# A change to a kernel

A Trainium2 kernel in raw Bass. Each change is traced through the code before it is run; then its result is given, and at the end why.

## The inputs

From the reference program:

~~~python
kernel_name = 'mk_seq_postln_d2_jaxref_r8_320b33'
~~~

The reference program's inputs, by name, type and shape:

~~~text
L0_attn_x: float32 [1, 2048, 128]
L0_attn_wq: float32 [128, 1024]
L0_attn_wk_down: float32 [128, 64]
L0_attn_wv_down: float32 [128, 64]
L0_attn_wk_up: float32 [32, 128]
L0_attn_wv_up: float32 [32, 128]
L0_attn_wo: float32 [1024, 128]
L0_ffn_w_gate: float32 [352, 128]
L0_ffn_w_up: float32 [352, 128]
L0_ffn_w_down: float32 [128, 352]
L1_attn_Wq: float32 [128, 128]
L1_attn_bq: float32 [128]
L1_attn_Wk: float32 [32, 128]
L1_attn_bk: float32 [32]
L1_attn_Wv: float32 [32, 128]
L1_attn_bv: float32 [32]
L1_attn_Wo: float32 [128, 128]
L1_attn_bo: float32 [128]
L1_ffn_gate_w: float32 [128, 8]
L1_ffn_gate_b: float32 [8]
L1_ffn_expert_w: float32 [8, 128, 128]
L1_ffn_expert_b: float32 [8, 128]
~~~

## The kernel

This version passes the check below. Parts that the changes do not touch are left out, as marked.

~~~python
import numpy as np
import concourse.bass as bass
from concourse import mybir
from contextlib import ExitStack
P = 128
T = 2048
D = 128
NT = T // P
QC = 512
NC = T // QC
QT = QC // P
HG = 4
LAT = 32
SHIFT = 3 * LAT
KR = SHIFT + 1
G0, G1 = 2, 4
HD0, HD1 = 128, 8
FF = 352
FB = 16
NE = 8
EPS = 1e-5
NEG = -1e30
VW0, VW1 = 64, 32
EXPONENT = 0x7f800000
NS = 4
NP_RING = 8
QUANT_STAGES = 11
CONST_W = 4 * P + 12
def constants():
    c = np.zeros((P, CONST_W), np.float32)
    i = np.arange(P)
    c[:, 0:P] = np.eye(P)
    c[:, P:2 * P] = np.where(i[:, None] > i[None, :], NEG, 0.0)
    c[:, 2 * P:3 * P] = np.where(i[None, :] > i[:, None], NEG, 0.0)
    for h in range(HG):
        c[:, 3 * P + h] = (i < SHIFT) & ((i % LAT) // HD1 == h)
    c[:, 3 * P + 4:3 * P + 8] = -0.5
    return c
def build(nc, A):
    f32, f32r, bf16, u32 = mybir.dt.float32, mybir.dt.float32r, mybir.dt.bfloat16, mybir.dt.uint32
    ACT, ALU, AX = mybir.ActivationFunctionType, mybir.AluOpType, mybir.AxisListType.X
    ctx = ExitStack()
    with ctx:
        def sb(name, shape, dt=f32):
            return ctx.enter_context(nc.sbuf_tensor(name, shape, dt))
        def flat(x):
            return x.rearrange("p q d -> p (q d)")
        def sem(name):
            return ctx.enter_context(nc.semaphore(name))
# ... lines 50 to 54 left out
        X = sb("X", [P, NT, D])
        XT = sb("XT", [P, T])
        KO0 = sb("KO0", [KR, G0, T], f32r)
        KO1 = sb("KO1", [KR, G1, T], f32r)
        QO = sb("QO", [KR, 3, HG, QC], f32r)
        QBUF = [QO[:, b, :, :] for b in range(3)] + [KO0[:, 0, :].rearrange("p (h q) -> p h q", h=HG)]
        QB = sb("QB", [SHIFT, QC], f32r)
        V0 = sb("V0", [P, NT, G0, VW0])
        V1 = sb("V1", [P, NT, G1, VW1])
        MP = sb("MP", [P, 4, HG, QT, NC])
        MS = sb("MS", [P, HG * QT])
        MR = sb("MR", [HG * QT, P], f32r)
        PR = sb("PR", [P, NP_RING, QC])
        OS = sb("OS", [P, 2, QC])
        OR = sb("OR", [P, QT, HG])
        ON = sb("ON", [P, QT, D])
        ONT = sb("ONT", [P, G0, QC])
        R = sb("R", [P, QT, D])
        ST = sb("ST", [P, QT, 6])
        MV = sb("MV", [P, QT, 2])
        VE = sb("VE", [P, QT])
        RS = sb("RS", [P, QT])
# ... lines 77 to 80 left out
        WQF = sb("WQF", [P, G0, P])
        WK3 = sb("WK3", [P, G0, SHIFT])
        WVO = sb("WVO", [P, G0, D])
# ... lines 84 to 86 left out
        WGT = sb("WGT", [P, FF])
        WUT = sb("WUT", [P, FF])
        WDT = sb("WDT", [P, 3, D])
        NQ = QT * FF
# ... lines 91 to 94 left out
        H = sb("H", [P, QT, FF])
        wq = flat(H[:, :, :])[:, 0:1024]
        wqT = qc[:, 0:1024].rearrange("p (h d) -> p h d", d=D)
        XQ = sb("XQ", [P, QT, D])
        XQT = sb("XQT", [P, QC])
        HQT = sb("HQT", [P, QT, 3, P])
# ... lines 101 to 116 left out
        ACC, GWT = XQ, HQT[0:NE, :, 0, :]
        TMP = [x[:, 0:NE * D].rearrange("p (e d) -> p e d", e=NE) for x in (qa, qc)]
        OUT = sb("OUT", [P, QT, D])
        UNUSED = sb("UNUSED", [P, 1])
        GL = sb("GL", [P, QT, NE])
        GP = sb("GP", [P, QT, NE])
        G2 = sb("G2", [P, QT, NE])
        GM = sb("GM", [P, QT, 1])
        GS = sb("GS", [P, QT, 1])
        GW = sb("GW", [P, QT, NE])
        ps = ctx.enter_context(nc.psum_tensor("ps", [P, 8, QC], f32))
        OUT_BANKS = (4, 5)
        SCORE_BANKS = (2, 3)
        ld = {n: sem("loaded_" + n) for n in ("x", "attn0", "ffn0", "attn1", "moe", "const")}
        side_full = sem("side_full")
        side_free = [sem(f"side_free{b}") for b in range(NS)]
        shifted = sem("shifted")
        ones_set = sem("ones_set")
        heads_copied = sem("heads_copied")
        made = sem("made")
        chain = sem("chain")
# ... lines 138 to 143 left out
        q_ready = sem("q_ready")
        var_ready = sem("var_ready")
        rstd_ready = sem("rstd_ready")
        logits_ready = sem("logits_ready")
        act_out = sem("act_out")
        summed = sem("summed")
# ... lines 150 to 154 left out
        def buffer_of(layer, it):
            return it % 3 if layer == 0 else it
        def queries(layer, c, g, it):
            return [("q1" if layer else "q0", g, c, buffer_of(layer, it))]
        def maxima(layer, c, g, it, chunks=None):
            top = c + 1 if layer == 0 else NC
            return [("max", layer, h, q, kc, c, g, buffer_of(layer, it)) for h in range(HG) for q in range(QT)
                    for kc in chunks or range(top)]
        def keys0(c):
            return [("xT", c)] + [("k0", g, c) for g in range(G0)] + [("v0", c)]
        def outs0(c, g):
            return [("out0", b, c, g) for b in range(2)]
        def gaps(text, steps):
            numbers = [int(n) for n in text.split()]
            assert len(numbers) == len(steps)
            return list(zip(numbers, steps))
        def quantised(name, *rest):
            return [(1, (name, *rest, stage)) for stage in range(QUANT_STAGES)]
        def attended0(c):
            return (gaps("4 3 4", [("on0", 1), ("y0", c), ("norm0", c)])
                    + quantised("quant_x", c, 0) + quantised("quant_x", c, 1)
                    + gaps("2 3 1 1 1 1 2 1 1 1", [("xq", c)] + [("gate", q) for q in range(QT)] + [("silu",)]
                           + [("up", q) for q in range(QT)]))
        def rest0(c):
            out = []
            for q in range(QT):
                h = quantised("quant_h", q)
                out += h[:3] + ([(0, ("hqT", q - 1))] if q else []) + h[3:]
            return out + gaps("3 3 4 2 3 1 1 1 1", [("hqT", QT - 1), ("down", c), ("norm1", c), ("x2T", c)]
                              + [("k1", g, c) for g in range(G1)] + [("v1", c)])
        def chunk1(c):
            return gaps("4 2 4 3 2 3 3 3 1 2 2 2 2 2 2 2 2 4 3",
                        [("on1", c), ("y1", c), ("norm2", c), ("x3T", c), ("logits", c), ("gate_exp",), ("gate_w",),
                         ("gwT", c), ("ebias", c)] + [("expert", q, e) for q in range(QT) for e in range(2)]
                        + [("stats", c), ("final", c)])
        fold = [("wqT", 0), ("wqT", 1), ("wupT",), ("fold_q",), ("fold_o",)]
        ffn_weights = (sum((quantised("quant_w", piece) for piece in range(5)), [])
                       + gaps("1 2 1 1", [("w1T",), ("wgT",), ("wuT",), ("wdT",)]))
        iters0 = [(c, g) for c in range(NC) for g in range(G0)]
        SCALE = (HD0 ** -0.5, HD1 ** -0.5)
        KO = (KO0, KO1)
        VO = (V0, V1)
        MADE = ("row_max", "quant_x", "quant_h", "norm1", "norm2", "gate_w")
        QUANTS = ("quant_x", "quant_h", "quant_w")
        BY_VECTOR = ("norm0", "quant_w", "stats", "final") + MADE
        BY_SCALAR = ("silu", "gate_exp")
        BANKLESS = BY_VECTOR + BY_SCALAR
        ON_ACT = ("xT", "wqT", "wupT", "fold_q", "fold_o", "v0", "wgT", "wuT", "wdT", "w1T", "on0", "on1", "xq",
                  "gate", "hqT", "x2T", "x3T", "gwT", "shift")
        def key_tiles(layer, c):
            return (c + 1) * QT if layer == 0 else NT
        def first_query(layer, c, kt):
            return max(0, kt - c * QT) * P if layer == 0 else 0
        def interleave(behind, many):
            total = sum(gap for gap, _ in behind)
            scale = min(1, len(many) / total) if behind else 1
            out, taken, at = [], 0, 0
            for gap, step in behind:
                at += gap * scale
                out += many[taken:int(at)] + [step]
                taken = int(at)
            return out + many[taken:]
        def iteration(layer, c, g, beside, behind, urgent, carry, it):
            slots = key_tiles(layer, c) * HG
            early, late = beside[:HG - 1], interleave(behind, beside[HG - 1:])
            for slot in range(slots):
                yield ("scores", layer, c, g, it, slot // HG, slot % HG)
                if slot < HG - 1:
                    yield from early[slot:slot + 1]
                elif slot == HG - 1:
                    yield from carry + urgent
                else:
                    n, m = len(late), slots - HG
                    yield from late[n * (slot - HG) // m:n * (slot - HG + 1) // m]
                    if slot % HG == HG - 1:
                        for h in range(HG):
                            yield ("products", layer, c, g, it, slot // HG - 1, h)
        def last_products(layer, c, g, it):
            return [("products", layer, c, g, it, key_tiles(layer, c) - 1, h) for h in range(HG)]
        def stream(part, with_queries=True):
            out, starts, at, before = [], [], 0, 0
            for entry in part:
                layer, c, g, it = entry[:4]
                todo = maxima(*entry)
                n = len(todo)
                asked = ((keys0(c) if layer == 0 and g == 0 else []) + queries(layer, c, g, it)) if with_queries else []
                lead = before / 2
                out += [(at - lead + 0.7 * lead * i / len(asked) - 0.1, s) for i, s in enumerate(asked)]
                out += [(at + i, s) for i, s in enumerate(todo)]
                if len(entry) == 4 or NC - 1 in entry[4]:
                    b = buffer_of(layer, it)
                    out += [(at + n - 0.5, ("row_max", layer, c, b)), (at + n + 2.5, ("shift", layer, c, b))]
                starts.append(at)
                at, before = at + n, n
            return sorted(out, key=lambda e: e[0]), starts, at
        def between(out, lo, hi):
            return [s for place, s in out if lo <= place < hi]
        def steps0():
            part = [(0, c, g, i) for i, (c, g) in enumerate(iters0)]
            work, starts, end = stream(part)
            cuts = [a + (b - a) * 3 // 8 for a, b in zip(starts[1:], starts[2:] + [end])] + [end + HG, end + HG]
            before = between(work, -1, cuts[0])
            yield from before[:1] + fold + before[1:]
            carry, outs, behind = [], [], ffn_weights
            cuts = cuts[:-1] + [end + HG]
            for i, (_, c, g, it) in enumerate(part):
                beside = between(work, cuts[i], cuts[i + 1]) if i < len(part) - 1 else []
                if i == len(part) - 1:
                    beside = queries(1, 0, 0, 0) + maxima(1, 0, 0, 0, range(NC - 2))
                yield from iteration(0, c, g, beside, behind, outs, carry, it)
                carry, outs = last_products(0, c, g, it), outs0(c, g)
                behind = attended0(c) if g == G0 - 1 else gaps("4", [("on0", 0)]) + (rest0(c - 1) if c else [])
            yield from carry + outs
            beside = queries(1, 0, 1, 1) + maxima(1, 0, 0, 0, [NC - 2]) + queries(1, 0, 2, 2)
            beside += maxima(1, 0, 1, 1, range(NC - 1)) + maxima(1, 0, 2, 2, range(NC - 1))
            yield from interleave(attended0(NC - 1) + rest0(NC - 1), beside)
            yield from between(stream([(1, 0, 0, 0, [NC - 1])], False)[0], -1, QC)
        def steps1(c, first, last):
            part = ([(1, c, g, g) for g in range(G1)] + ([] if last else [(1, c + 1, g, g) for g in range(2)]))
            n = len(maxima(*part[0]))
            if first:
                part = [(1, c, 1, 1, [NC - 1]), (1, c, 2, 2, [NC - 1])] + part[3:]
                work, starts, end = stream(part)
                work = [e for e in work if e[1][:3] not in (("q1", 1, c), ("q1", 2, c))]
                till = starts[4] + n * 3 // 8
                cuts = [i * till // G1 for i in range(G1 + 1)]
                cuts[0] = -1
            else:
                work, starts, end = stream(part)
                cuts = [n * (g + 1) + n * 3 // 8 for g in range(G1 + 1)]
                cuts = [min(cut, end + HG) for cut in cuts]
            carry = [] if first else last_products(1, c, G1 - 1, G1 - 1)
            for g in range(G1):
                outs = [("out1", g - 1)] if g else [] if first else [("out1", G1 - 1)]
                behind = [] if g or first else chunk1(c - 1)
                yield from iteration(1, c, g, between(work, cuts[g], cuts[g + 1]), behind, outs, carry, g)
                carry = last_products(1, c, g, g)
            if last:
                yield from carry + [("out1", G1 - 1)] + interleave(chunk1(c), [])
        def padded(steps):
            steps = list(steps)
            n = sum(is_side(s) for s in steps)
            return steps + [("pad",)] * (-n % NS)
        def is_side(step):
            return step[0] not in ("scores", "products") + BANKLESS
        def name_of(item):
            kind = item[0]
            if kind in ("k0", "k1", "on0", "out0", "hqT", "wqT"):
                return item[:2]
            return (kind, item[3]) if kind == "q0" else (kind,)
        def needs(step):
            kind = step[0]
            if kind == "max":
                _, layer, h, q, kc, c, g, b = step
                return [("q0", b), ("k0", g)] if layer == 0 else [("k1", g)]
            return {"fold_q": [("wqT", 0), ("wqT", 1), ("wupT",)], "fold_o": [("wupT",)],
                    "k0": [("xT",)], "v0": [("xT",)], "q0": [("xT",), ("fold_q",)],
                    "on0": [("out0", 0), ("out0", 1)], "on1": [("out1",)],
                    "y0": [("on0", 0), ("on0", 1), ("fold_o",)], "y1": [("on1",), ("w1T",)],
                    "gate": [("xq",), ("wgT",)], "up": [("wuT",)], "down": [("hqT", q) for q in range(QT)] + [("wdT",)],
                    "k1": [("x2T",), ("w1T",)], "v1": [("x2T",)], "q1": [("x2T",), ("w1T",)],
                    "logits": [("x3T",)], "ebias": [("gwT",)]}.get(kind, [])
        def is_made(step):
            return step[0] in MADE and not (step[0] in QUANTS and step[-1] < QUANT_STAGES - 1)
        def made_for(item):
            kind = item[0]
            return {"shift": ("row_max",), "xq": ("quant_x",), "hqT": ("quant_h", item[-1]), "x2T": ("norm1",), "x3T": ("norm2",),
                    "gwT": ("gate_w",)}.get(kind)
        def name_of_made(step):
            return step[:2] if step[0] == "quant_h" else step[:1]
        def is_zero(value):
            return isinstance(value, int) and value == 0
        class Count:
            def __init__(self, steps):
# ... lines 329 to 332 left out
                self.heads = sum(k in ("q0", "k0", "k1") for k in kinds)
                self.rstd = sum(k in ("y0", "down", "y1", "stats") for k in kinds)
                self.acts = sum(k in BY_SCALAR for k in kinds)
                self.logits = kinds.count("logits")
                self.outs = sum(k in ("out0", "out1") for k in kinds)
                self.groups = kinds.count("q0") + kinds.count("q1")
                self.bases = kinds.count("q1")
                self.shifts = kinds.count("shift")
                self.iterations = sum(s[0] == "scores" and s[5:] == (0, 0) for s in steps)
                self.tiles = sum(s[0] == "expert" and s[2] == 1 for s in steps)
                self.chunks = kinds.count("final")
            def plus(self, other, times=1):
                new = Count([])
                new.side = self.side + other.side * times
                new.made = self.made + other.made * times
                new.units = self.units + other.units * times
                new.heads = self.heads + other.heads * times
                new.rstd = self.rstd + other.rstd * times
                new.acts = self.acts + other.acts * times
                new.logits = self.logits + other.logits * times
                new.outs = self.outs + other.outs * times
                new.groups = self.groups + other.groups * times
                new.bases = self.bases + other.bases * times
                new.shifts = self.shifts + other.shifts * times
                new.iterations = self.iterations + other.iterations * times
                new.tiles = self.tiles + other.tiles * times
                new.chunks = self.chunks + other.chunks * times
                return new
# ... lines 361 to 365 left out
        def start_of(c):
            return n1.plus(loop_steps, c - 1)
        def parts(engine, walk):
            walk(part0, Count([]), 0)
            walk(first1, n0, 0)
            with engine.Fori(1, NC - 1) as c:
                walk(padded(steps1(c, False, False)), start_of(c), HG)
            walk(padded(steps1(NC - 1, False, True)), start_of(NC - 1), HG)
        @block.sync
        def _(sp):
# ... lines 376 to 390 left out
            for r in range(3):
                sp.dma_start(bq3[r * LAT:(r + 1) * LAT, :],
                             A["L1_attn_bq"].rearrange("(g r) -> r g", g=G1), allow_slow_non_contiguous=True).then_inc(ld["attn1"], 16)
                for j in range(HG):
                    sp.dma_start(bk3[r * LAT + j * HD1:r * LAT + (j + 1) * HD1, :],
                                 A["L1_attn_bk"].rearrange("(g r) -> r g", g=G1), allow_slow_non_contiguous=True).then_inc(ld["attn1"], 16)
            for dst, name, n in ((bv_b, "L1_attn_bv", LAT), (bo_b, "L1_attn_bo", D)):
                sp.dma_start(dst[:, :], A[name].rearrange("(a n) -> a n", a=1).broadcast_to([P, n])).then_inc(ld["attn1"], 16)
# ... lines 399 to 402 left out
            out_v = A["out"].rearrange("b (t p) d -> p (b t) d", p=P)
            def walk(steps, n, lag):
                k, chunks = 0, 0
                for step in steps:
                    if step[0] == "shift":
                        sp.wait_ge(side_free[k % NS], n.side // NS + k // NS + 2)
                        dst = QBUF[step[3]][SHIFT:KR, :, :].rearrange("o h (q p) -> o (h q) p", p=P)
                        sp.dma_start(dst.bitcast(f32), MR[:, :].bitcast(f32)).then_inc(shifted, 16)
                    elif step[0] == "final":
                        chunks += 1
                        sp.wait_ge(tile_out, n.chunks + chunks)
                        c = step[1]
                        to = out_v[:, c * QT:(c + 1) * QT, :] if isinstance(c, int) else out_v[:, bass.ds(c * QT, QT), :]
                        sp.dma_start(to, OUT[:, :, :]).then_inc(stored, 16)
                    k += is_side(step)
# ... lines 418 to 421 left out
        def _(pe):
# ... lines 423 to 554 left out
            def scores(step, n, u):
                _, layer, c, g, it, kt, h = step
                nb = SCORE_BANKS[layer]
                q0 = first_query(layer, c, kt)
                causal = layer == 0 and kt >= c * QT
                pe.wait_ge(exp_done, n.units + 4 + max(0, u + 1 - nb))
                dst = ps[:, 8 - nb + u % nb, :]
                m = nc.tensor.matmul(dst[:, q0:QC], KO[layer][:, g, kt * P:(kt + 1) * P], QBUF[buffer_of(layer, it)][:, h, q0:QC],
                                     start=True, stop=not causal)
                if causal:
                    m = nc.tensor.matmul(dst[:, q0:q0 + P], ident_b[:, :], mask_kq[:, :], start=False, stop=True)
                m.then_inc(score_full, 1)
# ... lines 567 to 579 left out
            def walk(steps, n, lag):
                k, u, p, made_here, outs, groups, its = 0, 0, -lag, 0, 0, 0, 0
                at, made_at = {}, {}
                if not is_zero(n.side):
                    for j in range(NS):
                        pe.wait_ge(side_free[j], n.side // NS + 1)
                for step in steps:
                    kind = step[0]
                    if is_made(step):
                        made_here += 1
                        made_at[name_of_made(step)] = made_here
                    if kind in BANKLESS:
                        continue
                    if kind == "products":
                        products(step, n, p, outs)
                        p += 1
                        continue
                    for name in needs(step):
                        if name in at:
                            j = at[name]
                            pe.wait_ge(side_free[j % NS], n.side // NS + j // NS + 2)
                            if kind == "max":
                                del at[name]
                    if kind == "scores":
                        if step[5:] == (0, 0):
                            if is_zero(n.units) and its == 0:
                                pe.wait_ge(ones_set, 1)
                            its += 1
                            pe.wait_ge(shifted, 16 * (n.iterations + its + 1))
                        scores(step, n, u)
                        u += 1
                        continue
                    if made_for(step) is not None:
                        pe.wait_ge(made, n.made + made_at[made_for(step)])
                    if kind in ("out0", "out1"):
                        outs += 1
                        pe.wait_ge(out_free, n.outs + outs)
                    if kind in ("q0", "q1"):
                        groups += 1
                        q_at[step[3]] = n.groups + groups
                    if kind == "max" and step[7] in q_at:
                        pe.wait_ge(q_ready, q_at.pop(step[7]))
                    if step == ("wqT", 0):
                        pe.wait_ge(ld["attn0"], 16 * 6)
                        pe.wait_ge(consts_set, 1)
                        pe.wait_ge(weights_ready, 1)
                    if kind == "w1T":
                        pe.wait_ge(ld["attn1"], N_ATTN1)
                        pe.wait_ge(ld["moe"], 64)
                    if kind == "wgT":
                        pe.wait_ge(weights_ready, 2)
                    side_item(step, n, k)
                    at[name_of(step)] = k
                    k += 1
# ... lines 634 to 637 left out
        def _(act):
            def copy(out, in_):
                return nc.scalar.activation(out, in_, ACT.Copy)
            def side_item(item, n, k, lag):
# ... lines 642 to 645 left out
                def full():
                    act.wait_ge(side_full, n.side + k + 1)
                if kind in ("out0", "out1"):
                    b = OUT_BANKS[item[1]] if kind == "out0" else OUT_BANKS[0]
                    if kind == "out1" or item[1] == 0:
                        act.wait_ge(pv_done, n.units + NP_RING - lag + pv_at[0])
                    copy(OS[:, item[1] % 2, :], ps[:, b, :]).then_inc(out_free, 1)
                if kind in ("q0", "k0", "k1"):
                    full()
                    if kind != "q0":
                        dst = KO[kind == "k1"][0:SHIFT, item[1], item[2] * QC:(item[2] + 1) * QC]
                    if kind == "q0":
                        for h in range(HG):
                            i = copy(QBUF[item[3]][0:LAT, h, :], bank[h * LAT:(h + 1) * LAT, :])
                    elif kind == "k1":
                        i = nc.scalar.activation(dst, bank[0:SHIFT, :], ACT.Identity, bias=bk3[:, item[1]:item[1] + 1])
                    else:
                        i = copy(dst, bank[0:SHIFT, :])
                    i.then_inc(heads_copied, 1)
                if kind not in ON_ACT:
                    return
                full()
                if kind == "xT" or kind == "x2T":
                    i = copy(XT[:, item[1] * QC:(item[1] + 1) * QC], bank)
                elif kind == "wqT":
                    i = copy(wqT[:, 4 * item[1]:4 * item[1] + 4, :], tiles)
                elif kind == "wupT":
                    i = copy(wupT[:, :, :], bank[:, 0:2 * LAT].rearrange("p (h d) -> p h d", d=LAT))
                elif kind == "fold_q":
# ... lines 675 to 687 left out
                elif kind == "w1T":
                    act.wait_ge(ld["attn1"], N_ATTN1)
                    copy(WO1T[:, :], bank[:, P:2 * P])
                    copy(WKV1T[:, :], bank[:, 2 * P:2 * P + 2 * LAT])
# ... lines 692 to 696 left out
                elif kind == "shift":
                    shifts_at[0] += 1
                    act.wait_ge(shifted, 16 * (n.shifts + shifts_at[0]))
                    i = copy(MR[:, :], bank[0:HG * QT, 0:P])
                elif kind in ("on0", "on1"):
# ... lines 702 to 706 left out
                elif kind == "hqT":
                    q = item[1]
                    copy(HQT[:, q, 0:2, :], bank[:, 0:2 * P].rearrange("p (j d) -> p j d", d=D))
                    i = copy(HQT[0:FF - 2 * P, q, 2, :], bank[0:FF - 2 * P, 2 * P:3 * P])
                elif kind == "x3T":
                    i = copy(X2T[:, :], bank)
                elif kind == "gwT":
                    i = copy(GWT, bank[0:NE, :].rearrange("e (q p) -> e q p", p=P))
                i.then_inc(free, 1)
            pv_at, gate_at, shifts_at = [0], [0], [0]
            def walk(steps, n, lag):
                k, u, logits = 0, 0, 0
                pv_at[0] = shifts_at[0] = 0
                for step in steps:
                    kind = step[0]
                    if kind == "scores":
                        _, layer, c, g, it, kt, h = step
                        q0 = first_query(layer, c, kt)
                        nb = SCORE_BANKS[layer]
                        act.wait_ge(score_full, n.units + u + 1)
                        act.wait_ge(pv_done, n.units + u + 1)
                        nc.scalar.activation(PR[:, u % NP_RING, q0:QC], ps[:, 8 - nb + u % nb, q0:QC], ACT.Exp,
                                             scale=SCALE[layer]).then_inc(exp_done, 1)
                        u += 1
                    elif kind == "products":
                        if step[5] == key_tiles(step[1], step[2]) - 1:
                            pv_at[0] = pv_seen(steps, step)
                    elif kind == "silu":
                        j = gate_at[0]
                        act.wait_ge(side_free[j % NS], n.side // NS + j // NS + 2)
                        nc.scalar.activation(H[:, :, :], H[:, :, :], ACT.Silu).then_inc(act_out, 1)
                    elif kind == "gate_exp":
                        act.wait_ge(logits_ready, n.logits + logits)
                        nc.scalar.activation(GP[:, :, :], GL[:, :, :], ACT.Exp).then_inc(act_out, 1)
                    elif is_side(step):
                        logits += kind == "logits"
                        if kind == "gate":
                            gate_at[0] = k
                        side_item(step, n, k, lag)
                        k += 1
            def pv_seen(steps, step):
                return 1 + sum(s[0] == "products" for s in steps[:[s is step for s in steps].index(True)])
            act.wait_ge(consts_set, 1)
            parts(act, walk)
        @block.gpsimd
        def _(pool):
            nc.gpsimd.memset(V0[:, :, :, :], 1.0).then_inc(stored, 16)
            nc.gpsimd.memset(V1[:, :, :, :], 1.0).then_inc(exp_done, 4)
            nc.gpsimd.memset(MS[:, :], 0.0).then_inc(pv_done, NP_RING)
            nc.gpsimd.memset(RS[:, :], 0.0).then_inc(side_free[0], 1)
            nc.gpsimd.memset(VE[:, :], 0.0).then_inc(side_free[1], 1)
            nc.gpsimd.memset(GS[:, :, :], 0.0).then_inc(side_free[2], 1)
            nc.gpsimd.memset(GM[:, :, :], 0.0).then_inc(summed, 2)
            pool.wait_ge(summed, 2)
            nc.gpsimd.memset(GW[:, :, :], 0.0).then_inc(side_free[3], 1)
            pool.wait_ge(side_free[3], 1)
            nc.gpsimd.memset(G2[:, :, :], 0.0).then_inc(consts_set, 1)
            pool.wait_ge(consts_set, 1)
            nc.gpsimd.memset(KO0[SHIFT:KR, :, :].bitcast(f32), 1.0).then_inc(shifted, 16)
            pool.wait_ge(shifted, 16)
            nc.gpsimd.memset(KO1[SHIFT:KR, :, :].bitcast(f32), 1.0).then_inc(ones_set, 1)
            def rstd(n):
                pool.wait_ge(var_ready, n)
                nc.gpsimd.tensor_tensor(RS[:, :], VE[:, :], minus_half, ALU.pow).then_inc(rstd_ready, 1)
            def masked(n, par):
                pool.wait_ge(q_base, n)
                nc.gpsimd.tensor_tensor(QBUF[par][0:SHIFT, 0, :], QB[:, :].bitcast(f32),
                                        head_mask[0:SHIFT, 0:1].broadcast_to([SHIFT, QC]), ALU.mult)
                for h in range(1, HG):
                    m = nc.gpsimd.tensor_scalar(QBUF[par][0:SHIFT, h, :], QB[:, :].bitcast(f32), head_mask[0:SHIFT, h:h + 1],
                                                1.0, ALU.mult, ALU.mult)
                m.then_inc(q_ready, 1)
            def sum_experts(q, links):
                t = TMP[q % 2]
                for w in (4, 2, 1):
                    links = links + 1
                    nc.gpsimd.tensor_tensor(t[:, 0:w, :], t[:, 0:w, :], t[:, w:2 * w, :], ALU.add).then_inc(pool_chain, 1)
                    pool.wait_ge(pool_chain, links)
                nc.gpsimd.tensor_tensor(ACC[:, q, :], ACC[:, q, :], t[:, 0, :], ALU.add).then_inc(summed, 1)
                return links
            def walk(steps, n, lag):
                k, rs, bases, groups, tiles, heads = 0, 0, 0, 0, 0, 0
                for step in steps:
                    kind = step[0]
                    if kind in ("y0", "y1", "down", "stats"):
                        rs += 1
                        rstd(n.rstd + rs)
                    heads += kind in ("q0", "k0", "k1")
                    groups += kind in ("q0", "q1")
                    if kind == "q0":
                        if rs:
                            pool.wait_ge(rstd_ready, n.rstd + rs)
                        pool.wait_ge(heads_copied, n.heads + heads)
                        q = QBUF[step[3]]
                        nc.gpsimd.tensor_copy(q[LAT:2 * LAT, :, :], q[0:LAT, :, :]).then_inc(q_ready, 1)
                        pool.wait_ge(q_ready, n.groups + groups)
                    if kind == "q1":
                        bases += 1
                        masked(n.bases + bases, step[3])
                    if kind == "expert" and step[2] == 1:
                        pool.wait_ge(side_free[k % NS], n.side // NS + k // NS + 2)
                        sum_experts(step[1], 3 * (n.tiles + tiles))
                        tiles += 1
                    k += is_side(step)
            pool.wait_ge(ld["const"], 16)
            pool.wait_ge(ones_set, 1)
            parts(pool, walk)
        @block.vector
        def _(dve):
            v = nc.vector
            S = {"links": 0}
            def link(ins):
                S["links"] += 1
                ins.then_inc(chain, 1)
                dve.wait_ge(chain, S["links"])
            def quantise(stage, out, src, rows, width, end):
                nb = width // FB
                s, a, t = src, qa[0:rows, 0:width], qc[0:rows, 0:width]
# ... lines 825 to 852 left out
                elif end is not None:
                    v.engine_nop().then_inc(end, 1)
            def statistics(src, out):
                for q in range(QT):
                    i = v.bn_stats(ST[:, q, :], src[:, q, :])
                link(i)
                for q in range(QT):
                    i = v.bn_aggr(MV[:, q, :], ST[:, q, :])
                link(i)
                v.tensor_scalar(VE[:, :], MV[:, :, 1], EPS, None, ALU.add).then_inc(var_ready, 1)
            def normalise(out, src, rstd):
                dve.wait_ge(rstd_ready, rstd)
                for q in range(QT):
                    i = v.tensor_scalar(out[:, q, :], src[:, q, :], MV[:, q, 0:1], RS[:, q:q + 1], ALU.subtract, ALU.mult)
                return i
            def tails(dst, tail, bank, bias=None):
                lo = slice(tail * LAT, (tail + 1) * LAT)
                if bias is None:
                    return v.tensor_tensor(dst[lo, :], bank[lo, :], dst[lo, :].bitcast(f32), ALU.subtract)
                return v.scalar_tensor_tensor(dst[lo, :], bank[lo, :], bias[lo, :], dst[lo, :].bitcast(f32), ALU.add,
                                              ALU.subtract)
            def chunk_of(c):
                return X[:, c * QT:(c + 1) * QT, :] if isinstance(c, int) else X[:, bass.ds(c * QT, QT), :]
            def gate_weights(acts):
                bc = lambda x: x.broadcast_to([P, QT, NE])
                dve.wait_ge(act_out, acts)
                link(v.tensor_reduce(GS[:, :, :], GP[:, :, :], AX, ALU.add))
                link(v.reciprocal(GM[:, :, :], GS[:, :, :]))
                link(v.tensor_tensor(G2[:, :, :], GP[:, :, :], bc(GM[:, :, :]), ALU.mult))
                link(v.scalar_tensor_tensor(GW[:, :, :], G2[:, :, :], 0.1, G2[:, :, :], ALU.is_ge, ALU.mult))
                link(v.tensor_reduce(GS[:, :, :], GW[:, :, :], AX, ALU.add))
                link(v.scalar_tensor_tensor(GM[:, :, :], GS[:, :, :], 0.0, GS[:, :, :], ALU.is_equal, ALU.add))
                link(v.reciprocal(GS[:, :, :], GM[:, :, :]))
                return v.tensor_tensor(GW[:, :, :], GW[:, :, :], bc(GS[:, :, :]), ALU.mult)
            def side_item(item, n, k, cnt):
# ... lines 888 to 903 left out
                elif kind == "q1":
                    g = item[1]
                    if cnt.groups > 1 or not is_zero(n.groups):
                        dve.wait_ge(q_ready, n.groups + cnt.groups - 1)
                    link(v.tensor_scalar(QB[:, :], bank[0:SHIFT, :], bq3[:, g:g + 1], None, ALU.add))
                    link(tails(QB[:, :], 2, bank, bq3[:, g:g + 1]))
                    v.engine_nop().then_inc(q_base, 1)
                    v.engine_nop().then_inc(free, 1)
                elif kind == "v1":
                    for g in range(G1):
# ... lines 914 to 921 left out
                elif kind == "up":
                    q = item[1]
                    if q == 0:
                        dve.wait_ge(act_out, n.acts + cnt.acts)
                    v.tensor_tensor(H[:, q, :], H[:, q, :], bank[:, 0:FF], ALU.mult).then_inc(free, 1)
                elif kind == "pad":
                    v.tensor_copy(UNUSED[:, :], bank[:, 0:1]).then_inc(free, 1)
                else:
                    chunk_item(item, bank, tiles, free, n, cnt)
            def chunk_item(item, bank, tiles, free, n, cnt):
                kind = item[0]
                if kind == "out0":
# ... lines 934 to 946 left out
                elif kind in ("y0", "down"):
                    link(v.tensor_tensor(R[:, :, :], tiles, chunk_of(item[1]), ALU.add))
                    v.engine_nop().then_inc(free, 1)
                    statistics(R, None)
                elif kind == "y1":
                    link(v.tensor_tensor(R[:, :, :], tiles, bo_b[:, :].unsqueeze(1).broadcast_to([P, QT, D]), ALU.add))
                    v.engine_nop().then_inc(free, 1)
                    link(v.tensor_tensor(R[:, :, :], R[:, :, :], chunk_of(item[1]), ALU.add))
                    statistics(R, None)
                elif kind == "logits":
                    bc = lambda x: x.broadcast_to([P, QT, NE])
                    link(v.tensor_tensor(GL[:, :, :], bank[:, 0:QT * NE].rearrange("p (q e) -> p q e", e=NE),
                                         gb_b[:, :].unsqueeze(1).broadcast_to([P, QT, NE]), ALU.add))
                    v.engine_nop().then_inc(free, 1)
                    link(v.tensor_reduce(GM[:, :, :], GL[:, :, :], AX, ALU.max))
                    v.tensor_tensor(GL[:, :, :], GL[:, :, :], bc(GM[:, :, :]), ALU.subtract).then_inc(logits_ready, 1)
                elif kind == "ebias":
                    v.tensor_tensor(ACC[:, :, :], tiles, R[:, :, :], ALU.add).then_inc(free, 1)
                elif kind == "expert":
                    q, half = item[1:]
                    if half == 0:
                        dve.wait_ge(summed, n.tiles + cnt.tiles + 1)
                    v.tensor_tensor(TMP[q % 2][:, 4 * half:4 * half + 4, :], tiles,
                                    GW[:, q, 4 * half:4 * half + 4].unsqueeze(2).broadcast_to([P, 4, D]),
                                    ALU.mult).then_inc(free, 1)
            def quantise_weights(piece, stage):
                if piece == 0 and stage == 0:
                    dve.wait_ge(ld["ffn0"], 16 * 5)
                    dve.wait_ge(ld["attn1"], N_ATTN1)
                    dve.wait_ge(ld["moe"], 64)
                if piece == 4:
                    quantise(stage, wd[:, :], wd[:, :], P, FF, weights_ready)
                    return
                w = (wg, wu)[piece // 2]
                if piece % 2 == 0:
                    two = w[:, 0:2, :].rearrange("p t d -> p (t d)")
                    quantise(stage, two, two, P, 2 * D, None)
                else:
                    quantise(stage, w[0:FF - 2 * P, 2, :], w[0:FF - 2 * P, 2, :], FF - 2 * P, D, None)
            def bankless(step, n, cnt):
                kind = step[0]
                rstd = n.rstd + cnt.rstd
                if kind == "row_max":
                    _, layer, c, b = step
                    top = c + 1 if layer == 0 else NC
                    v.tensor_reduce(MS[:, :], MP[:, b, :, :, 0:top].rearrange("p h q k -> p (h q) k"), AX, ALU.max,
                                    negate=True).then_inc(made, 1)
                elif kind == "norm0":
                    link(normalise(chunk_of(step[1]), R, rstd))
                elif kind == "quant_x":
                    _, c, half, stage = step
                    h = QT // 2
                    quantise(stage, flat(XQ[:, half * h:(half + 1) * h, :]),
                             flat(X[:, c * QT + half * h:c * QT + (half + 1) * h, :]), P, h * D, made)
                elif kind == "quant_h":
                    _, q, stage = step
                    quantise(stage, H[:, q, :], H[:, q, :], P, FF, made)
                elif kind == "norm1":
                    normalise(chunk_of(step[1]), R, rstd).then_inc(made, 1)
                elif kind == "norm2":
                    normalise(R, R, rstd).then_inc(made, 1)
                elif kind == "gate_w":
                    gate_weights(n.acts + cnt.acts).then_inc(made, 1)
                elif kind == "quant_w":
                    quantise_weights(*step[1:])
                elif kind == "stats":
                    dve.wait_ge(summed, n.tiles + cnt.tiles + 2)
                    statistics(ACC, None)
                else:
                    dve.wait_ge(stored, 16 * (n.chunks + cnt.chunks))
                    normalise(OUT[:, :, :], ACC, n.rstd + cnt.rstd).then_inc(tile_out, 1)
            def walk(steps, n, lag):
                if not is_zero(n.side):
                    dve.sem_clear(chain)
                    S["links"] = 0
                cnt = Count([])
                k, own, own_kind = 0, None, ""
                for step in steps:
                    kind = step[0]
                    if kind in ("scores", "products"):
                        continue
                    if kind in ("q0", "k0", "k1"):
                        cnt.heads += 1
                    if kind in ("q0", "q1"):
                        cnt.groups += 1
                    if kind in BY_SCALAR:
                        cnt.acts += 1
                        continue
                    mine = kind not in ON_ACT
                    if kind in QUANTS and step[-1] > 0:
                        bankless(step, n, cnt)
                        continue
                    if mine and own is not None and not (kind == "max" and own_kind == "max"):
                        dve.wait_ge(side_free[own % NS], n.side // NS + own // NS + 2)
                        own = None
                    if kind in BANKLESS:
                        if kind == "final":
                            cnt.chunks += 1
                        bankless(step, n, cnt)
                    if is_side(step):
                        side_item(step, n, k, cnt)
                        if kind not in ON_ACT:
                            own, own_kind = k, kind
                        k += 1
                    if kind in ("y0", "y1", "down", "stats"):
                        cnt.rstd += 1
                    if kind == "expert" and step[2] == 1:
                        cnt.tiles += 1
                if own is not None:
                    dve.wait_ge(side_free[own % NS], n.side // NS + own // NS + 2)
            dve.wait_ge(ld["const"], 16)
            dve.wait_ge(consts_set, 1)
            v.tensor_copy(ident_b[:, :], ident)
            v.tensor_copy(mask_kq[:, :], const[:, P:2 * P])
            v.tensor_copy(mask_qk[:, :], const[:, 2 * P:3 * P])
            dve.wait_ge(ld["attn0"], 16 * 6)
            for g in range(G0):
                for r in range(3):
                    link(v.tensor_copy(WK3[:, g, r * LAT:(r + 1) * LAT], wkd[:, g * LAT:(g + 1) * LAT]))
            v.engine_nop().then_inc(weights_ready, 1)
            parts(dve, walk)
_INS = ['L0_attn_x', 'L0_attn_wq', 'L0_attn_wk_down', 'L0_attn_wv_down', 'L0_attn_wk_up', 'L0_attn_wv_up',
# ... lines 1069 to 1071 left out
def kernel(**inputs):
    import concourse.bacc as bacc
    from concourse.bass_utils import run_bass_kernel_spmd
    nc = bacc.Bacc("TRN2", target_bir_lowering=False, num_devices=1)
    arrays = {name: np.ascontiguousarray(inputs[name]) for name in _INS}
    arrays["consts"] = constants()
    A = {name: nc.dram_tensor("in_" + name, a.shape, mybir.dt.from_np(a.dtype), kind="ExternalInput").ap()
         for name, a in arrays.items()}
    A["out"] = nc.dram_tensor("result", (1, T, D), mybir.dt.float32, kind="ExternalOutput").ap()
    build(nc, A)
    r = run_bass_kernel_spmd(nc, [{"in_" + name: a for name, a in arrays.items()}], core_ids=[0])
    return r.results[0]["result"]
~~~

## The check

Each version is built for the chip and then run in the instruction-level simulator with its race detector on. The run must end, and the outputs must be finite and agree with the reference within bounds. A version can fail by a data race, a semaphore race, a deadlock, NaN or inf, wrong values, a read of memory that it has not written, or a refusal by the build. The simulator fills memory that was never written with NaN and refuses most reads of bytes that still belong to an earlier tile.

## Change 1, to the kernel above

~~~diff
--- before.py
+++ after.py
@@ -24,6 +24,7 @@
 EXPONENT = 0x7f800000
 NS = 4
 NP_RING = 8
+LEAD = 1 / 4
 QUANT_STAGES = 11
 CONST_W = 4 * P + 12
 def constants():
@@ -183,10 +184,11 @@
             return out + gaps("3 3 4 2 3 1 1 1 1", [("hqT", QT - 1), ("down", c), ("norm1", c), ("x2T", c)]
                               + [("k1", g, c) for g in range(G1)] + [("v1", c)])
         def chunk1(c):
-            return gaps("4 2 4 3 2 3 3 3 1 2 2 2 2 2 2 2 2 4 3",
-                        [("on1", c), ("y1", c), ("norm2", c), ("x3T", c), ("logits", c), ("gate_exp",), ("gate_w",),
-                         ("gwT", c), ("ebias", c)] + [("expert", q, e) for q in range(QT) for e in range(2)]
-                        + [("stats", c), ("final", c)])
+            return (gaps("4 2 4 3 2 3 3 1 1 1 1 0 2 2 0", [("on1", c), ("y1", c), ("norm2", c), ("x3T", c), ("logits", c),
+                         ("gate_exp",), ("gate_w",), ("expert", 0, 0), ("expert", 0, 1), ("gwT", c), ("ebias", c),
+                         ("sum", 0), ("expert", 1, 0), ("expert", 1, 1), ("sum", 1)])
+                    + gaps("2 2 0 2 2 0 4 3", [("expert", 2, 0), ("expert", 2, 1), ("sum", 2), ("expert", 3, 0),
+                                               ("expert", 3, 1), ("sum", 3), ("stats", c), ("final", c)]))
         fold = [("wqT", 0), ("wqT", 1), ("wupT",), ("fold_q",), ("fold_o",)]
         ffn_weights = (sum((quantised("quant_w", piece) for piece in range(5)), [])
                        + gaps("1 2 1 1", [("w1T",), ("wgT",), ("wuT",), ("wdT",)]))
@@ -198,7 +200,7 @@
         QUANTS = ("quant_x", "quant_h", "quant_w")
         BY_VECTOR = ("norm0", "quant_w", "stats", "final") + MADE
         BY_SCALAR = ("silu", "gate_exp")
-        BANKLESS = BY_VECTOR + BY_SCALAR
+        BANKLESS = BY_VECTOR + BY_SCALAR + ("sum",)
         ON_ACT = ("xT", "wqT", "wupT", "fold_q", "fold_o", "v0", "wgT", "wuT", "wdT", "w1T", "on0", "on1", "xq",
                   "gate", "hqT", "x2T", "x3T", "gwT", "shift")
         def key_tiles(layer, c):
@@ -238,7 +240,7 @@
                 todo = maxima(*entry)
                 n = len(todo)
                 asked = ((keys0(c) if layer == 0 and g == 0 else []) + queries(layer, c, g, it)) if with_queries else []
-                lead = before / 2
+                lead = before * 2 / 3
                 out += [(at - lead + 0.7 * lead * i / len(asked) - 0.1, s) for i, s in enumerate(asked)]
                 out += [(at + i, s) for i, s in enumerate(todo)]
                 if len(entry) == 4 or NC - 1 in entry[4]:
@@ -252,10 +254,11 @@
         def steps0():
             part = [(0, c, g, i) for i, (c, g) in enumerate(iters0)]
             work, starts, end = stream(part)
-            cuts = [a + (b - a) * 3 // 8 for a, b in zip(starts[1:], starts[2:] + [end])] + [end + HG, end + HG]
+            cuts = [a + int((b - a) * LEAD) for a, b in zip(starts[1:], starts[2:] + [end])] + [end + HG, end + HG]
             before = between(work, -1, cuts[0])
-            yield from before[:1] + fold + before[1:]
-            carry, outs, behind = [], [], ffn_weights
+            FFN_A, FFN_B = 2 * QUANT_STAGES, 4 * QUANT_STAGES
+            yield from before[:1] + fold + before[1:5] + interleave(ffn_weights[:FFN_A], before[5:])
+            carry, outs, behind = [], [], ffn_weights[FFN_A:FFN_B]
             cuts = cuts[:-1] + [end + HG]
             for i, (_, c, g, it) in enumerate(part):
                 beside = between(work, cuts[i], cuts[i + 1]) if i < len(part) - 1 else []
@@ -263,25 +266,24 @@
                     beside = queries(1, 0, 0, 0) + maxima(1, 0, 0, 0, range(NC - 2))
                 yield from iteration(0, c, g, beside, behind, outs, carry, it)
                 carry, outs = last_products(0, c, g, it), outs0(c, g)
-                behind = attended0(c) if g == G0 - 1 else gaps("4", [("on0", 0)]) + (rest0(c - 1) if c else [])
+                behind = attended0(c) if g == G0 - 1 else gaps("4", [("on0", 0)]) + (rest0(c - 1) if c else ffn_weights[FFN_B:])
             yield from carry + outs
-            beside = queries(1, 0, 1, 1) + maxima(1, 0, 0, 0, [NC - 2]) + queries(1, 0, 2, 2)
-            beside += maxima(1, 0, 1, 1, range(NC - 1)) + maxima(1, 0, 2, 2, range(NC - 1))
+            beside = queries(1, 0, 1, 1) + maxima(1, 0, 0, 0, [NC - 2]) + maxima(1, 0, 1, 1, range(NC - 1))
             yield from interleave(attended0(NC - 1) + rest0(NC - 1), beside)
             yield from between(stream([(1, 0, 0, 0, [NC - 1])], False)[0], -1, QC)
         def steps1(c, first, last):
             part = ([(1, c, g, g) for g in range(G1)] + ([] if last else [(1, c + 1, g, g) for g in range(2)]))
             n = len(maxima(*part[0]))
             if first:
-                part = [(1, c, 1, 1, [NC - 1]), (1, c, 2, 2, [NC - 1])] + part[3:]
+                part = [(1, c, 1, 1, [NC - 1])] + part[2:]
                 work, starts, end = stream(part)
-                work = [e for e in work if e[1][:3] not in (("q1", 1, c), ("q1", 2, c))]
-                till = starts[4] + n * 3 // 8
+                work = [e for e in work if e[1][:3] != ("q1", 1, c)]
+                till = starts[4] + int(n * LEAD)
                 cuts = [i * till // G1 for i in range(G1 + 1)]
                 cuts[0] = -1
             else:
                 work, starts, end = stream(part)
-                cuts = [n * (g + 1) + n * 3 // 8 for g in range(G1 + 1)]
+                cuts = [n * (g + 1) + int(n * LEAD) for g in range(G1 + 1)]
                 cuts = [min(cut, end + HG) for cut in cuts]
             carry = [] if first else last_products(1, c, G1 - 1, G1 - 1)
             for g in range(G1):
@@ -339,7 +341,7 @@
                 self.bases = kinds.count("q1")
                 self.shifts = kinds.count("shift")
                 self.iterations = sum(s[0] == "scores" and s[5:] == (0, 0) for s in steps)
-                self.tiles = sum(s[0] == "expert" and s[2] == 1 for s in steps)
+                self.tiles = kinds.count("sum")
                 self.chunks = kinds.count("final")
             def plus(self, other, times=1):
                 new = Count([])
@@ -662,6 +664,12 @@
                     else:
                         i = copy(dst, bank[0:SHIFT, :])
                     i.then_inc(heads_copied, 1)
+                    if kind == "q0":
+                        heads_at[0] += 1
+                        act.wait_ge(heads_copied, n.heads + heads_at[0])
+                        copy(QBUF[item[3]][LAT:2 * LAT, :, :], QBUF[item[3]][0:LAT, :, :]).then_inc(q_ready, 1)
+                    else:
+                        heads_at[0] += 1
                 if kind not in ON_ACT:
                     return
                 full()
@@ -713,10 +721,10 @@
                 elif kind == "gwT":
                     i = copy(GWT, bank[0:NE, :].rearrange("e (q p) -> e q p", p=P))
                 i.then_inc(free, 1)
-            pv_at, gate_at, shifts_at = [0], [0], [0]
+            pv_at, gate_at, shifts_at, heads_at = [0], [0], [0], [0]
             def walk(steps, n, lag):
                 k, u, logits = 0, 0, 0
-                pv_at[0] = shifts_at[0] = 0
+                pv_at[0] = shifts_at[0] = heads_at[0] = 0
                 for step in steps:
                     kind = step[0]
                     if kind == "scores":
@@ -785,26 +793,19 @@
                 nc.gpsimd.tensor_tensor(ACC[:, q, :], ACC[:, q, :], t[:, 0, :], ALU.add).then_inc(summed, 1)
                 return links
             def walk(steps, n, lag):
-                k, rs, bases, groups, tiles, heads = 0, 0, 0, 0, 0, 0
+                k, rs, bases, tiles = 0, 0, 0, 0
                 for step in steps:
                     kind = step[0]
                     if kind in ("y0", "y1", "down", "stats"):
                         rs += 1
                         rstd(n.rstd + rs)
-                    heads += kind in ("q0", "k0", "k1")
-                    groups += kind in ("q0", "q1")
-                    if kind == "q0":
-                        if rs:
-                            pool.wait_ge(rstd_ready, n.rstd + rs)
-                        pool.wait_ge(heads_copied, n.heads + heads)
-                        q = QBUF[step[3]]
-                        nc.gpsimd.tensor_copy(q[LAT:2 * LAT, :, :], q[0:LAT, :, :]).then_inc(q_ready, 1)
-                        pool.wait_ge(q_ready, n.groups + groups)
                     if kind == "q1":
                         bases += 1
                         masked(n.bases + bases, step[3])
-                    if kind == "expert" and step[2] == 1:
-                        pool.wait_ge(side_free[k % NS], n.side // NS + k // NS + 2)
+                    if kind in ("expert", "ebias"):
+                        last = k
+                    if kind == "sum":
+                        pool.wait_ge(side_free[last % NS], n.side // NS + last // NS + 2)
                         sum_experts(step[1], 3 * (n.tiles + tiles))
                         tiles += 1
                     k += is_side(step)
@@ -972,6 +973,7 @@
             def quantise_weights(piece, stage):
                 if piece == 0 and stage == 0:
                     dve.wait_ge(ld["ffn0"], 16 * 5)
+                if piece == 4 and stage == 0:
                     dve.wait_ge(ld["attn1"], N_ATTN1)
                     dve.wait_ge(ld["moe"], 64)
                 if piece == 4:
@@ -1006,7 +1008,8 @@
                 elif kind == "norm2":
                     normalise(R, R, rstd).then_inc(made, 1)
                 elif kind == "gate_w":
-                    gate_weights(n.acts + cnt.acts).then_inc(made, 1)
+                    link(gate_weights(n.acts + cnt.acts))
+                    v.engine_nop().then_inc(made, 1)
                 elif kind == "quant_w":
                     quantise_weights(*step[1:])
                 elif kind == "stats":
@@ -1032,6 +1035,9 @@
                     if kind in BY_SCALAR:
                         cnt.acts += 1
                         continue
+                    if kind == "sum":
+                        cnt.tiles += 1
+                        continue
                     mine = kind not in ON_ACT
                     if kind in QUANTS and step[-1] > 0:
                         bankless(step, n, cnt)
@@ -1050,8 +1056,6 @@
                         k += 1
                     if kind in ("y0", "y1", "down", "stats"):
                         cnt.rstd += 1
-                    if kind == "expert" and step[2] == 1:
-                        cnt.tiles += 1
                 if own is not None:
                     dve.wait_ge(side_free[own % NS], n.side // NS + own // NS + 2)
             dve.wait_ge(ld["const"], 16)
~~~

### Trace

1. Hunks in order.
 - `LEAD = 1 / 4` replaces 3/8 in the cuts.
 - `chunk1` moves expert tile 0 ahead of `gwT`/`ebias` and adds `("sum", q)` steps (TMP, ACC, GW, `summed`).
 - BANKLESS gains "sum".
 - `lead` becomes two thirds (QBUF slots, MP).
 - `steps0` splits `ffn_weights` at 22 and 44 (qa, qc, weight staging).
 - `queries(1,0,2,2)` and its first maxima move into `steps1`.
 - `Count.tiles` counts "sum".
 - Scalar takes over the q0 copy into rows 32:64 (`heads_copied`, `q_ready`). Pool loses that copy and waits for its sums on `last`.
 - The `attn1`/`moe` wait moves to weight piece 4.
 - `gate_w` gains a link and an `engine_nop`.
 - Vector counts tiles at "sum".

2. Gap lists. `gaps` asserts equal lengths. The first string has 15 numbers: on1, y1, norm2, x3T, logits (5), gate_exp, gate_w (7), two experts (9), gwT, ebias (11), sum 0, two experts, sum 1 (15). The second has 8 numbers and 8 steps. The build does not stop here.

3. Does layer 0 overwrite a live query buffer? Iteration i emits work from `starts[i+1] + n/4` to `starts[i+2] + n/4`. The lone q0 of entry i+3 sits at `starts[i+2] + n/3 - 0.1`; with n=16 that is 5.2, past the cut at 4. It falls in iteration i+1, after the scores of i, whose slot `it % 3` it reuses. With keys present, q0 is last in `asked`, so later still. Scalar writes after `full()`, which PE raises after those scores. The buffer is dead by then.

4. Is a shift emitted too late? It sits at entry end + 2.5, and the smallest cut is entry end + `int(16 * LEAD)` = 4. First trip: shift at 18.5, cut at 20, PE waits `shifted` at 32, which is 16 from the memset plus one DMA. Last entry: cut at `end + HG`. Layer 1 has n=64 and cut 16. Each shift precedes its scores.

5. `steps1` first trip. The part is (1,c,1) with 16 maxima, then g=2, g=3, next 0, next 1 with 64 each: starts 0, 16, 80, 144, 208. `till` = 224 and cuts are -1, 56, 112, 168, 224. q1 for g=2 lands at 5.2 and for g=3 at 37.2, both in iteration 0; buffer 2 is long idle and buffer 3 lies in KO0, whose layer-0 scores are over. Shifts for 1, 2 and 3 land at 18.5, 82.5 and 146.5, before iterations 1, 2 and 3. q1 of next 0 lands near 101, in iteration 1 after the scores of buffer 0; next 1 near 165, in iteration 2 after buffer 1. A middle loop trip places q1 of entry g+2 at `n(g+1) + n/3`, past the cut, so entry 4 falls in iteration 2. Entry 5 is asked in iteration 3 and its maxima start there, so `q_at` is popped in the same walk. The handover at 5n + n/4 matches the next trip's first cut at n + n/4.

6. Scalar's new copy. It reads rows 0:32 just written by the four copies and waits `heads_copied` at `n.heads + heads_at[0]`. `heads_at` grows for q0, k0 and k1, as `Count.heads` does, and only this line's increments raise that semaphore. The last copy completes last, since the Trainium skill's PSUM page makes Scalar's queue strict FIFO. It is an SBUF-to-SBUF copy between 32-row quadrants, legal for Scalar. The copy touches rows 32:64 only. The q0 tail on Vector is in left-out lines.

7. Can `q_ready` now be met by mixed increments, Scalar's for q0 and Pool's for q1? The eight q0 increments come from Scalar in order. At the first q1, Vector has `cnt.groups` = 9 and runs `dve.wait_ge(q_ready, n.groups + cnt.groups - 1)`, that is 8, before QB is written and `q_base` raised; Pool's `masked` waits `q_base`. So Pool's ninth increment follows all of Scalar's, and the same chain orders Pool's write of QBUF after Scalar's copies. Pool's removed waits on `rstd_ready`, `heads_copied` and `q_ready` guarded only the removed copy; RS rewrites still follow `var_ready`, which Vector raises after its normalise.

8. Early weight quantisation writes qa and qc, and `wqT` is a view of qc that `fold_q` reads. Could piece 0 overwrite it? The order is xT, fold, then `before[1:5]` = k0, k0, v0, q0, and only then quant_w. Stage 0 is `mine` with `own` = q0, so Vector first waits q0's `side_free`. q0's matmul on PE comes after `fold_q` and `fold_o`, and Scalar's copies of the folds precede its q0 copies. The reads of wqT are finished. The placement of the four side items is what closes this.

9. The other pieces. `ffn_weights[22:44]` runs in iteration 0. The rest, piece 4 and w1T to wdT, runs in iteration 1, ahead of `attended0(0)` in iteration 2, where `gate` reads WGT. PE waits `weights_ready` at 2 before wgT. The `ffn0` wait remains at piece 0. The `attn1`/`moe` wait at piece 4 still precedes Vector's first layer-1 bias use, `rest0(0)` in iteration 3. The wg, wu and wd staging is declared in left-out lines, so whether iteration 1's `out0` work touches an alias of it cannot be shown.

10. Expert tile 0 before `ebias`. It reads GW, now behind `link(gate_weights(...))`, which waits on the chain; `made` rises afterwards for PE's gwT. TMP[0] reuse: `summed >= n.tiles + 1` with an initial 2 covers the previous chunk's tile 2, TMP[0]'s last reader. Tile 1 waits `n.tiles + 2`, covering the previous tile 3; tile 2 waits `n.tiles + 3`, covering sum 0; stats waits `n.tiles + 6`, all four sums.

11. Does Pool's sum 0 see both TMP halves and ACC? `last` is the index of `ebias`, which follows both experts. Vector waits expert (0,1)'s free before `ebias` because `own` is still that expert across gwT. One wait on `ebias` therefore covers TMP and ACC. For tiles 1 to 3, `last` is the second half's index, and Vector waited for the first half. `last` is always set in the same walk.

12. "sum" elsewhere: PE skips it as BANKLESS, Scalar and SP treat it as no side item, and Vector continues before `bankless`, so it never falls into the `final` branch. The bank index k agrees everywhere. No cycle arises: sum 0 waits Vector's `ebias`, which needs no new sum.

13. Weighing. No printed line yields a race, a hang or a wrong value. The riskiest new access is quant_w writing qc over `wqT`, closed by `dve.wait_ge(side_free[own % NS], ...)` on q0. The remaining doubt is the unseen staging aliases and the unseen q0 tail. The forecast is a pass.

Verdict before the run: it passes the check (chance of passing: 80 in 100).

### Result

The version passed the check.

## Why change 1 passed

A near version failed with a data race:

~~~text
RaceCondition: Single-core race (core 0)
READ(GW) without proper synchronization with prior op WRITE(GW) which is DVE instruction #2212, but this READ is only synchronized with DVE instructions through #2211.
Prior Instruction I-17937 : DVE TensorTensor wait:S[chain]>=37 out=[dt.float32@GW_set:[[32, 128], [1, 32]]] in=[dt.float32@GW_set:[[32, 128], [1, 32]], dt.float32@GS_set:[[4, 128], [1, 4], [0, 8]]] op=AluOpType.mult  update:S[made]++1
Current Instruction I-17940 : DVE TensorTensor wait:S[summed]>=13 out=[dt.float32@qa_set:[[1408, 128], [1, 512]]] in=[dt.float32@ps_set:[[4096, 128], [1, 512]], dt.float32@GW_set:[[32, 128], [1, 4], [0, 128]]] op=AluOpType.mult  update:S[side_free0]++1
~~~

From that version to this one:

~~~diff
--- before.py
+++ after.py
@@ -1009,5 +1009,6 @@
                     normalise(R, R, rstd).then_inc(made, 1)
                 elif kind == "gate_w":
-                    gate_weights(n.acts + cnt.acts).then_inc(made, 1)
+                    link(gate_weights(n.acts + cnt.acts))
+                    v.engine_nop().then_inc(made, 1)
                 elif kind == "quant_w":
                     quantise_weights(*step[1:])
~~~

The easiest place to break is Vector's first expert read of `GW`. The new order puts `("expert", 0, 0)` directly after `("gate_w",)`. Before, `gwT` and `ebias` stood between them: PE waited on `made` for `gwT`, and Vector's next steps came behind that work. Now the same engine writes `GW` and then reads it.

The line that keeps this right is `link(gate_weights(n.acts + cnt.acts))`. `link` adds `ins.then_inc(chain, 1)` and `dve.wait_ge(chain, S["links"])`, so Vector waits for the multiply to complete. `v.engine_nop().then_inc(made, 1)` then still serves PE.

The near version had `gate_weights(...).then_inc(made, 1)` instead. Its message pairs I-17937, which writes `GW_set` and updates `made`, with I-17940, which reads `GW_set` and prints only the wait for `summed` at 13. The writer is DVE #2212 and the reader was ordered only through #2211. The wait value 13 fits `n.tiles + cnt.tiles` = 12 (8 from the two loop trips, 4 from `chunk1(2)` in the last walk), the last chunk; there `interleave(chunk1(c), [])` puts no maxima between the two steps, which likely explains why the message names that chunk.

The rule is in the message and in the Trainium skill's VectorE page: program order on Vector does not make a same-engine read-after-write safe. How the chip would behave is not run.

The trace in hindsight. The forecast was right. Two steps are false in a detail. Step 8 says that quant_w stage 0 finds `own` = q0, but `interleave` puts the first max ahead of it (gap 1, scale 1), so Vector waits for q0's `side_free` at that max and for the max's at stage 0; `wqT` is still protected. Step 11 says that `own` is still expert (0,1) across gwT, which holds only in the last chunk; elsewhere the gaps of 1 put a max after that expert, and Vector waits for the expert's free there, so the conclusion stands. Step 10 decided it: `GW` is "now behind `link(gate_weights(...))`, which waits on the chain". It gave this one sentence, while step 13 ranked quant_w over `wqT` as riskier; the near run shows that the `GW` read is what actually failed when unlinked. The recounts hold: 15 and 8 gaps, q1 at 5.2 and 37.2, cuts 56, 112, 168 and 224, and `summed` at `n.tiles + 1` covering the previous tile 2.

Step 6 infers that the last Scalar copy completes last from a page that says strict FIFO, which is not a statement about completion. Steps 6 and 9 left the q0 tail and the weight staging open in unseen lines; the pass settles both for the simulator only.

To carry over. When a reordering puts a Vector read straight after the Vector instruction that writes the same SBUF tile, check for a semaphore wait on that write's completion, because the engines that used to stand between them may have supplied the order.
